# A change to a kernel

A Trainium2 kernel in raw Bass. Each change is traced through the code before it is run; then its result is given, and at the end why.

## The inputs

From the reference program:

~~~python
kernel_name = 'mk_macaron_d2_jaxref_r8_3252b5'
~~~

The reference program's inputs, by name, type and shape:

~~~text
L0_attn_x: float32 [16, 256, 128]
L0_attn_w_qkv: float32 [384, 128]
L0_attn_w_gated: float32 [128, 128]
L0_attn_w_proj: float32 [128, 128]
L0_attn_gn_weight: float32 [128]
L0_attn_gn_bias: float32 [128]
L0_ffn_rW1: float32 [128, 512]
L0_ffn_rb1: float32 [512]
L0_ffn_rW2: float32 [512, 512]
L0_ffn_rb2: float32 [512]
L0_ffn_rW3: float32 [512, 8]
L0_ffn_rb3: float32 [8]
L0_ffn_eW1: float32 [8, 128, 512]
L0_ffn_eb1: float32 [8, 512]
L0_ffn_eW2: float32 [8, 512, 128]
L0_ffn_eb2: float32 [8, 128]
L1_attn_w_qkv: float32 [384, 128]
L1_attn_w_proj: float32 [128, 128]
L1_attn_b_proj: float32 [128]
L1_ffn_wq: float32 [128, 128]
L1_ffn_wk: float32 [128, 128]
L1_ffn_wv: float32 [128, 128]
L1_ffn_wp: float32 [128, 128]
L1_ffn_wo: float32 [128, 128]
L1_ffn_ln1_g: float32 [128]
L1_ffn_ln1_b: float32 [128]
L1_ffn_ln2_g: float32 [128]
L1_ffn_ln2_b: float32 [128]
L1_ffn_sel_w: float32 [128, 32]
L1_ffn_keys: float32 [32, 128, 128]
L1_ffn_values: float32 [32, 128, 128]
~~~

## The kernel

This version passes the check below. Parts that the changes do not touch are left out, as marked.

~~~python
from contextlib import ExitStack
import numpy as np
import concourse.bass as bass
from concourse import mybir
F32 = mybir.dt.float32
F32R = mybir.dt.float32r
BF16 = mybir.dt.bfloat16
U32 = mybir.dt.uint32
I32 = mybir.dt.int32
ALU = mybir.AluOpType
ACT = mybir.ActivationFunctionType
AX = mybir.AxisListType
P = 128
B, T, C = 16, 256, 128
TT = T // P
# ... lines 16 to 19 left out
E1, TOPK = 32, 4
FILL = 8
SENT = 12
PARTS = 3
SHARE = SENT * T
# ... lines 25 to 27 left out
EPS = 1e-5
# ... lines 29 to 36 left out
        self.psum, self.filled, self.emptied, self.per, self.banks = psum, filled, emptied, per, banks
    def nth(self, item, k):
        return item[0] * self.per + k + 1
    def bank(self, item, k):
        return self.psum[:, (item[1] * self.per + k) % self.banks, :]
    def done(self, item, k):
        return self.nth(item, k) + self.banks
class Pool_:
# ... lines 45 to 51 left out
    def sb(self, name, shape, dt=F32):
        return self.ctx.enter_context(self.nc.sbuf_tensor(f"{self.tag}_{name}", shape, dt))
    def ps(self, name, shape, dt=F32):
        return self.ctx.enter_context(self.nc.psum_tensor(f"{self.tag}_{name}", shape, dt))
    def sem(self, name):
        self.sems.append(self.nc.alloc_semaphore(f"{self.tag}_{name}"))
        return self.sems[-1]
def is_first(s, at=0):
    return isinstance(s, int) and s == at
def within(s, first, last):
    return not isinstance(s, int) or first <= s <= last
def before(item, n=1):
# ... lines 64 to 66 left out
def routed_ffn(nc, tag, x_sb, k, w):
    G, GT, NB = B // 2, 4, 4
# ... lines 69 to 72 left out
    W = GT * P
    HR, KR = 4, 3
    x_g = x_sb[:, :, :].rearrange("p (g t) c -> p g t c", t=GT)
    with ExitStack() as ctx:
        a = Pool_(nc, ctx, tag)
        xn = a.sb("xn", [P, 2, GT, C])
        stats, mv = a.sb("stats", [P, GT, 6]), a.sb("mv", [P, GT, 2])
        veps, rstd = a.sb("veps", [P, GT]), a.sb("rstd", [P, GT])
# ... lines 81 to 89 left out
        mask = a.sb("mask", [P, GT, E0], BF16)
# ... lines 91 to 136 left out
        def ring(name):
            taken = a.sem(f"{name}_taken")
# ... lines 139 to 146 left out
        zero, zero_set, zero_in = a.sb("zero", [P, FILL * C]), a.sem("zero_set"), a.sem("zero_in")
# ... lines 148 to 163 left out
        def _(pe):
# ... lines 165 to 235 left out
            def count(g):
# ... lines 237 to 275 left out
            def turn_weights(g):
                pe.wait_ge(g_ready, g + 1)
                for t in range(GT):
                    EXPERT[t % 2].free(pe, "weights", (g, t))
                    whole = d[:, t * E0:(t + 1) * E0, :].rearrange("p e s -> p (e s)")
# ... lines 281 to 284 left out
            def turn_slots(q):
                ea.done(pe, "out", (q, 2))
                ev.done(pe, "out", (q, 3))
                for b in range(NB):
                    EXPERT[b % 2].free(pe, "eos", (q, b))
                    whole = eot[:, b, :, :].rearrange("p e s -> p (e s)")
# ... lines 291 to 511 left out
        def _(dve):
# ... lines 513 to 582 left out
            def place(g):
                dve.wait_ge(off_ready, g + 1)
                rv.full(dve, "count", g)
                nc.vector.tensor_tensor(pos[:, :, :], rv.bank("count", g)[:, 0:GT * E0].rearrange("p (t e) -> p t e", t=GT),
                                        off[:, :, :], ALU.add).then_inc(rv_taken, 1)
# ... lines 588 to 777 left out
        self.psum, self.filled, self.emptied, self.banks = psum, filled, emptied, banks
# ... lines 779 to 786 left out
    def bank(self, it, name):
        return self.psum[:, self._place(it, name)[1] % self.banks, :]
    def done(self, it, name):
        return self.nth(it, name) + self.banks
# ... lines 791 to 808 left out
def heads_of(v):
    def at(vm, par, t):
        whole = vm[:, par, t, :, :]
# ... lines 812 to 827 left out
    def __init__(self, psum, filled, emptied, order, banks=2):
        self.psum, self.filled, self.emptied, self.order, self.banks = psum, filled, emptied, order, banks
        self.place = {item: n for n, item in enumerate(order)}
# ... lines 831 to 833 left out
    def bank(self, name, i):
        return self.psum[:, self.place[name, i] % self.banks, :]
    def full(self, eng, name, i):
        eng.wait_ge(self.filled, self.place[name, i] + 1)
    def done(self, eng, name, i):
        eng.wait_ge(self.emptied[name], self.turn[name, i])
# ... lines 840 to 842 left out
def retention(nc, tag, x_sb, k, io):
    x_b = x_sb[:, :, :].rearrange("p (b t) c -> p b t c", t=TT)
    NS, DB, AR, SB, VB = 16, 3, 3, 5, 4
    LAST = B + 4
    with ExitStack() as ctx:
# ... lines 848 to 851 left out
        stats, mv = a.sb("stats", [P, TT, 6]), a.sb("mv", [P, TT, 2])
        veps, rstd = a.sb("veps", [P, TT]), a.sb("rstd", [P, TT])
# ... lines 854 to 874 left out
        emptied = {name: desk_taken for name in ("xt", "o", "gm", "v", "gv", "g")}
        emptied.update(q=desk_turned, k=desk_turned)
        desk = Bench(a.ps("desk", [P, 2, 512]), a.sem("desk_filled"), emptied, order)
# ... lines 878 to 885 left out
        def batch(s, lag):
# ... lines 887 to 1101 left out
        def _(dve):
# ... lines 1103 to 1112 left out
            def mask(i, r, half):
# ... lines 1114 to 1250 left out
class Distances:
# ... lines 1252 to 1255 left out
        self.loaded, self.zeroed, self.made, self.split, self.bounced, self.stacked = [a.sem(n) for n in (
            "ms_loaded", "ms_zeroed", "ms_made", "ms_split", "ms_bounced", "ms_stacked")]
    def place(self, room):
# ... lines 1259 to 1265 left out
    def zero(self, pool):
# ... lines 1267 to 1271 left out
        self.nc.tensor.matmul(bank, self.wp, self.pe, start=True, stop=True).then_inc(self.made, 1)
# ... lines 1273 to 1292 left out
def positions_weights(nc, a, io, w):
# ... lines 1294 to 1314 left out
    def split(dve):
        dve.wait_ge(w.wp_loaded, 16)
        nc.vector.tensor_copy(w.wp_parts[:, 0, :, :], w.wp[:, :, :]).then_inc(w.wp_split, 1)
        dve.wait_ge(w.wp_split, 1)
        nc.vector.tensor_tensor(w.wp_rest[:, :, :], w.wp[:, :, :], w.wp_parts[:, 0, :, :], ALU.subtract)\
            .then_inc(w.wp_split, 1)
        dve.wait_ge(w.wp_split, 2)
        nc.vector.tensor_copy(w.wp_parts[:, 1, :, :], w.wp_rest[:, :, :]).then_inc(w.wp_split, 1)
        dve.wait_ge(w.wp_split, 3)
        nc.vector.tensor_tensor(w.wp_parts[:, 2, :, :], w.wp_rest[:, :, :], w.wp_parts[:, 1, :, :], ALU.subtract)\
            .then_inc(w.wp_split, 1)
# ... lines 1326 to 1328 left out
        opening = Opening(nc, Pool_(nc, ctx, f"{tag}o"), k, w, io, None if out is None else w.room[:, 20:20 + 2 * TT, :])
# ... lines 1330 to 1336 left out
class Forerun:
    COUNT = 2
    QK, REST = (14, 27), (17, 29)
    def __init__(self, nc, a, tag, x_sb, k, io, room):
        self.nc, self.k, self.io = nc, k, io
        self.x_b = x_sb[:, :, :].rearrange("p (b t) c -> p b t c", t=TT)
        self.stats, self.mv = a.sb("stats", [P, TT, 6]), a.sb("mv", [P, TT, 2])
        self.veps, self.rstd = a.sb("veps", [P, TT]), a.sb("rstd", [P, TT])
        words = room[:, :, :].rearrange("p t c -> p (t c)")
        place = 0
# ... lines 1347 to 1460 left out
def plain_attention(nc, tag, x_sb, k, io, begun, lead, room):
    x_b = x_sb[:, :, :].rearrange("p (b t) c -> p b t c", t=TT)
# ... lines 1463 to 1468 left out
    with ExitStack() as ctx:
        a = Pool_(nc, ctx, tag)
        wo, bp = a.sb("wo", [P, C]), a.sb("bp", [P, C])
        wq, stats, mv, veps, rstd = begun.wq, begun.stats, begun.mv, begun.veps, begun.rstd
# ... lines 1473 to 1494 left out
        desk_taken, yn_ready = a.sem("desk_taken"), a.sem("yn_ready")
        emptied = {name: desk_taken for name in ("m0", "m1", "xt", "v", "qk", "yb", "o", "lxt", "lqk", "lv")}
        emptied["yt"], emptied["lqk"] = yn_ready, lead.rest1
        desk = Bench(a.ps("desk", [P, 2, 512]), a.sem("desk_filled"), emptied, order)
        ln_stats, ln_aggr, ln_veps, ln_rstd, xn_ready, rest0, part1, parts_ready, bounced, stacked = (
# ... lines 1500 to 1512 left out
        def batch(s, lag):
            return s - lag if 0 <= s - lag < B else None
        def at(s, n, slot, first=0):
            i = batch(s, slot // NS) if n == slot % NS else None
            return i if i is not None and i >= first else None
        def ahead(s, n, slot, of=2):
# ... lines 1519 to 1884 left out
        def _(pool):
# ... lines 1886 to 1896 left out
            def split_maxima(i, half):
# ... lines 1898 to 1901 left out
                whole = nm[:, half, :, :]
# ... lines 1903 to 1949 left out
            def clear_values():
                nc.gpsimd.memset(vm[:, :, :, :, :].rearrange("p v t r c -> p (v t r c)"), 0.0).then_inc(vm_zero, 1)
                pool.wait_ge(vm_zero, 1)
                whole = vm[:, :, :, :, :]
                for first in (16, 2 * C):
                    nc.gpsimd.memset(bass.AP(whole.tensor, whole.offset + first, [list(whole.ap[0]), [QUAD * C, VB * TT], [C + 1, 2],
# ... lines 1956 to 1961 left out
class Lead:
    def __init__(self, nc, a, tag, x_sb, k, w, io, src):
        self.nc, self.k, self.w, self.io, self.src = nc, k, w, io, src
        self.x_b = x_sb[:, :, :].rearrange("p (b t) c -> p b t c", t=TT)
        self.wq, self.wo, self.yn, self.turn = a.sb("wq", [P, 3, C]), a.sb("wo", [P, C]), a.sb("yn", [P, T]), a.sb("turn", [P, 2, T])
        self.pe_hi, self.pe_lo = a.sb("pe_hi", [P, T], F32R), a.sb("pe_lo", [P, T], F32R)
        self.stats, self.mv = a.sb("stats", [P, TT, 6]), a.sb("mv", [P, TT, 2])
        self.minus = a.sb("minus", [P, TT])
        self.veps, self.rstd, self.nb = [a.sb(n, [P, 2, TT]) for n in ("veps", "rstd", "nb")]
        self.xn, self.xt = a.sb("xn", [P, TT, C]), a.sb("xt", [P, T])
        self.rest = a.sb("rest", [P, 2, T])
        self.parts = a.sb("parts", [P, 2, 3, 2, T], BF16)
# ... lines 1974 to 1983 stand in the diff
    def load(self, sp):
        io = self.io
        sp.dma_start(self.wq[:, :, :], io["w4"].rearrange("p (n c) -> p n c", c=C)).then_inc(self.loaded, 16)
        sp.dma_start(self.wo[:, :], io["w4p"]).then_inc(self.loaded, 16)
        sp.dma_start(self.yn[:, :], io["pe"]).then_inc(self.loaded, 16)
        sp.dma_start(self.turn[:, :, :], io["turn"]).then_inc(self.loaded, 16)
    def write(self, sp, i):
        if i >= 1:
            sp.wait_ge(self.stacked, i * LANDED)
            sp.sem_inc(self.passed, 1)
        sp.wait_ge(self.parts_ready, i + 1)
        write_slots(sp, self.parts[:, i % 2], self.scratch[i % 2], self.bounced)
    def read(self, sp, i):
        sp.wait_ge(self.bounced, (i + 1) * BOUNCED)
        for u, dst in enumerate((self.k.qs, self.k.ks)):
            sp.dma_start(dst[0:USED, self.buffer(i), :, :].rearrange("s h t -> s (h t)"),
# ... lines 2000 to 2005 stand in the diff
        nc = self.nc
        nc.vector.memset(self.vm[:, :, :, :, :].rearrange("p a b c d -> p (a b c d)"), 0.0).then_inc(self.vm_zero, 1)
# ... lines 2008 to 2010 left out
    def measure_tokens(self, dve, i):
        nc = self.nc
        if i:
            dve.wait_ge(self.ln_minus, i)
        for t in range(TT):
            nc.vector.bn_stats(self.stats[:, t, :], self.x_b[:, i, t, :]).then_inc(self.ln_stats, 1)
        dve.wait_ge(self.ln_stats, i * TT + TT)
        nc.vector.memset(self.k.idle, 0.0)
        for t in range(TT):
            last = nc.vector.bn_aggr(self.mv[:, t, :], self.stats[:, t, :])
        last.then_inc(self.ln_aggr, 1)
    def root(self, pool, i):
        nc, k = self.nc, self.k
        pool.wait_ge(self.ln_aggr, i + 1)
# ... lines 2025 to 2031 stand in the diff
        pool.wait_ge(self.ln_veps, 2 * i + 2)
        nc.gpsimd.tensor_tensor(self.rstd[:, :, :].rearrange("p u t -> p (u t)"), self.veps[:, :, :].rearrange("p u t -> p (u t)"),
                                k.minus_half[:, 0:2 * TT], ALU.pow).then_inc(self.ln_rstd, 1)
        pool.wait_ge(self.ln_minus, i + 1)
        pool.wait_ge(self.ln_rstd, i + 1)
        nc.gpsimd.tensor_tensor(self.nb[:, :, :], self.minus[:, :].unsqueeze(1).to_broadcast([P, 2, TT]), self.rstd[:, :, :], ALU.mult)\
            .then_inc(self.ln_shift, 1)
    def normal_tokens(self, act, i):
        act.wait_ge(self.ln_shift, i + 1)
        for t in range(TT):
            self.nc.scalar.activation(self.src[:, i, t, :], self.x_b[:, i, t, :], ACT.Identity, scale=self.rstd[:, 0, t:t + 1],
                                      bias=self.nb[:, 0, t:t + 1]).then_inc(self.src_ready, 1)
    def normal_twice(self, act, i):
        act.wait_ge(self.ln_shift, i + 1)
        for t in range(TT):
            self.nc.scalar.activation(self.xn[:, t, :], self.x_b[:, i, t, :], ACT.Identity, scale=self.rstd[:, 1, t:t + 1],
                                      bias=self.nb[:, 1, t:t + 1]).then_inc(self.xn_ready, 1)
# ... lines 2049 to 2088 left out
    def third_part(self, eng, i):
        eng.wait_ge(self.part2, i + 1)
        eng.tensor_tensor(self.parts[:, i % 2, 2, :, :], self.rest[:, :, :], self.parts[:, i % 2, 1, :, :],
                                     ALU.subtract).then_inc(self.parts_ready, 1)
class Opening:
# ... lines 2094 to 2096 left out
    DISPATCHED = 16 * TT * TOPK
    def __init__(self, nc, a, k, w, io, last=None):
        self.nc, self.k, self.w, self.io, self.a = nc, k, w, io, a
        groups, room = (B - SENT) // TT, w.room
        last = a.sb("last", [P, TT * T])[:, :] if last is None else last[:, :, :].rearrange("p n c -> p (n c)")
# ... lines 2102 to 2107 left out
        self.x_in, self.rows = [a.sem(f"x_in{n}") for n in range(self.XB)], {}
        self.x2, self.x2s = a.sb("x2", [P, self.X2B, TT, C]), a.sb("x2s", [P, T])
        self.s1, self.nb = a.sb("s1", [P, TT, C]), a.sb("nb", [P, TT])
        self.stats, self.mv = a.sb("stats", [P, TT, 6]), a.sb("mv", [P, TT, 2])
        self.veps, self.rstd = a.sb("veps", [P, TT]), a.sb("rstd", [P, TT])
        self.sel, self.best = a.sb("sel", [P, TT, E1]), a.sb("best", [P, TT, 8])
# ... lines 2114 to 2130 stand in the diff
        held = [eng.alloc_register(f"{self.a.tag}_{name}{r}_{n}") for n in range(2 * QUARTET)]
        eng.load(held, self.table[0:1, part * P + r * QUARTET:part * P + (r + 2) * QUARTET])
        last = REGION - P if part == 0 else (E1 - 1) * P
        return [eng.snap(reg, donate=True, min_val=0, max_val=last) for reg in held]
    def all_sent(self, eng, batches):
        for n in range(self.X2B):
            eng.wait_ge(self.sent[n], len(range(n, batches, self.X2B)) * self.DISPATCHED)
    def load(self, sp, r):
        if r % 2 == 0:
            both = self.registers(sp, "row", r, 0)
# ... lines 2141 to 2144 left out
        sp.dma_start(self.kv[:, n, :, :], self.io[("keys", "values")[n]]).then_inc(self.fetched, 16)
    def root(self, pool, i):
        nc, k = self.nc, self.k
# ... lines 2148 to 2154 stand in the diff
        nc.gpsimd.tensor_tensor(self.veps[:, :], self.mv[:, :, 0], self.rstd[:, :], ALU.mult).then_inc(self.s1_minus, 1)
        pool.wait_ge(self.s1_minus, i + 1)
        nc.gpsimd.tensor_tensor(self.nb[:, :], self.veps[:, :], k.minus_one[:, 0:TT], ALU.mult).then_inc(self.s1_shift, 1)
    def normal(self, act, i):
        act.wait_ge(self.s1_shift, i + 1)
        if i >= self.X2B:
            act.wait_ge(self.sent[i % self.X2B], len(range(i % self.X2B, min(i, SENT), self.X2B)) * self.DISPATCHED)
        for t in range(TT):
            self.nc.scalar.activation(self.x2[:, i % self.X2B, t, :], self.s1[:, t, :], ACT.Identity, scale=self.rstd[:, t:t + 1],
                                      bias=self.nb[:, t:t + 1]).then_inc(self.x2_ready, 1)
    def turn_tokens(self, pe, i, bank):
        pe.wait_ge(self.x2_ready, i * TT + TT)
# ... lines 2167 to 2169 left out
    def tokens(self, i):
        if i < SENT:
            return self.x2s[:, :]
        g, t = divmod(i - SENT, TT)
# ... lines 2174 to 2179 left out
                                       stop=True)
        return mm
    def take_selection(self, act, i, bank):
# ... lines 2183 to 2190 stand in the diff
    def gate_best(self, dve, i):
        dve.wait_ge(self.gate_step, i * self.STEPS + 2)
        self.nc.vector.memset(self.spare[:, 0:1], 0.0)
        for t in range(TT):
            last = self.nc.vector.max(self.best[:, t, :], self.sel[:, t, :])
        last.then_inc(self.gate_step, 1)
    def gate_left(self, dve, i):
        dve.wait_ge(self.gate_step, i * self.STEPS + 3)
        self.nc.vector.memset(self.best[:, :, TOPK:8], -1.0).then_inc(self.gate_step, 1)
        dve.wait_ge(self.gate_step, i * self.STEPS + 4)
        for t in range(TT):
            last = self.nc.vector.match_replace(self.left[:, t, :], self.best[:, t, :], self.sel[:, t, :], 0.0)
        last.then_inc(self.gate_step, 1)
    def gate_kept(self, dve, i):
        dve.wait_ge(self.gate_step, i * self.STEPS + 5)
        half, first = (i - SENT) // TT, (i - SENT) % TT * TT
        self.nc.vector.tensor_tensor(self.gates[half][:, first:first + TT, :], self.sel[:, :, :], self.left[:, :, :], ALU.subtract)\
            .then_inc(self.gate_step, 2)
        dve.wait_ge(self.gate_step, (i + 1) * self.STEPS)
        dve.sem_inc(self.gates_ready, 1)
    def gate_index(self, dve, i):
        dve.wait_ge(self.gate_step, i * self.STEPS + 3)
        self.nc.vector.memset(self.spare[:, 1:2], 0.0)
        for t in range(TT):
            last = self.nc.vector.max_index(self.index[:, t, :], self.best[:, t, :], self.sel[:, t, :])
        last.then_inc(self.gate_step, 1)
    def gate_number(self, dve, i):
        dve.wait_ge(self.gate_step, i * self.STEPS + 4)
        self.nc.vector.tensor_scalar(self.half[:, i * TT:(i + 1) * TT, :], self.best[:, :, 0:TOPK], 0.5, None, ALU.mult)
        self.nc.vector.tensor_copy(self.number[:, :, :], self.index[:, :, 0:TOPK]).then_inc(self.gate_step, 1)
# ... lines 2221 to 2227 stand in the diff
                                     ALU.is_equal).then_inc(self.gate_step, 1)
    def gate_mask(self, dve, i):
        dve.wait_ge(self.gate_step, i * self.STEPS + 6)
        if i:
            dve.wait_ge(self.sums_ready, i)
        for t in range(TT):
            last = self.nc.vector.tensor_reduce(self.mask[:, t, :], self.one[:, t, :, :].rearrange("p k e -> p e k"), AX.X, ALU.max)
        last.then_inc(self.gate_step, 1)
    def count_tokens(self, pe, i, bank):
        nc, k = self.nc, self.k
# ... lines 2238 to 2274 stand in the diff
            pool.wait_ge(self.x2_ready, (i + 1) * TT)
        t, c = divmod(n, TOPK)
        self.nc.gpsimd.indirect_dma_start(self.w.slots, bass.IndirectOffsetOnAxis(ap=self.row[:, i * TT + t, c:c + 1], axis=0),
# ... lines 2278 to 2284 stand in the diff
        return self.nc.vector.tensor_tensor(self.over[:, :], bank[0:E1, 0:SHARE // P], self.k.whole[0:E1, 0:SHARE // P],
                                            ALU.is_gt)
    def sort_tiles(self, dve):
        self.nc.vector.tensor_reduce(self.count[:, :], self.over[:, :], AX.X, ALU.add).then_inc(self.table_step, 1)
    def sort_spread(self, dve):
        dve.wait_ge(self.table_step, 1)
        self.nc.vector.tensor_copy(self.spread[:, :], self.count[:, :].to_broadcast([E1, P])).then_inc(self.table_step, 1)
    def sort_ends(self, pe, bank):
        pe.wait_ge(self.table_step, 2)
        return self.nc.tensor.matmul(bank[:, 0:2 * E1], self.spread[:, :], self.ends[:, :], start=True, stop=True)
    def sort_passed(self, dve, bank):
        self.nc.vector.tensor_scalar(self.passed[:, :], bank[:, 0:E1], self.k.rank, None, ALU.is_le)
        return self.nc.vector.tensor_scalar(self.width[:, :], bank[:, E1:2 * E1], -float(P), float(SHARE), ALU.mult, ALU.add)
    def sort_first(self, dve):
        self.nc.vector.tensor_tensor(self.width[:, :], self.width[:, :], self.passed[:, :], ALU.mult).then_inc(self.table_step, 1)
        self.nc.vector.tensor_reduce(self.pair[:, 1:2], self.passed[:, :], AX.X, ALU.add)
        dve.wait_ge(self.table_step, 3)
        self.nc.vector.tensor_reduce(self.pair[:, 0:1], self.width[:, :], AX.X, ALU.add).then_inc(self.table_step, 1)
    def sort_rows(self, dve):
        dve.wait_ge(self.table_step, 4)
        self.nc.vector.tensor_scalar(self.pair[:, 0:1], self.pair[:, 0:1], self.k.start, None, ALU.add)
        self.nc.vector.tensor_scalar(self.pair[:, 1:2], self.pair[:, 1:2], float(E1 - 1), float(P), ALU.min, ALU.mult)\
            .then_inc(self.table_turn, 1)
# ... lines 2308 to 2314 left out
def relative_attention(nc, tag, x_sb, k, io, w, opening, lead=None):
    x_b = x_sb[:, :, :].rearrange("p (b t) c -> p b t c", t=TT)
# ... lines 2317 to 2321 left out
    with ExitStack() as ctx:
        a = Pool_(nc, ctx, tag)
        if lead is None:
            far.place(opening.kv[:, 0, :, :])
        led, lead = lead is not None, lead or Lead(nc, a, f"{tag}l", x_sb, k, w, io, opening.src)
        xt, src, vm, yn, turn, pe_hi, pe_lo, wo = (lead.xt, lead.src, lead.vm, lead.yn, lead.turn, lead.pe_hi, lead.pe_lo, lead.wo)
        stacked, vm_zero, pe_split = lead.stacked, lead.vm_zero, lead.pe_split
# ... lines 2329 to 2336 left out
        s1, stats3, mv3 = opening.s1, opening.stats, opening.mv
        sr = Ring(a.ps("sr", [P, SB, 512]), a.sem("sr_filled"), a.sem("sr_emptied"), NR, SB)
        tr = [Ring(a.ps(f"tr{e}", [P, 1, 512]), a.sem(f"tr{e}_filled"), a.sem(f"tr{e}_emptied"), NR // 2, 1)
              for e in range(2)]
        y_ps = a.ps("y", [P, 512])
        desk = Desk(a.ps("desk", [P, 1, 512]), a.sem("desk_filled"), a.sem("desk_emptied"),
                    [("count", 5, SENT), ("counts", B + 1, 1), ("table", B + 2, 1), ("rz", 3, B), ("v", 1, B), ("o", 3, B),
                     ("ends", B + 1, 1), ("xt", 0, B), ("qk", 0, B), ("x2t", 3, B),
# ... lines 2345 to 2352 stand in the diff
        minus = free[:, 4 * BAND + 4 * T:4 * BAND + 6 * T].rearrange("p (n k) -> p n k", n=SB)
        slide = nc.dram_tensor(f"{tag}_slide", (2, TT, P, BAND + 1), F32, kind="Internal").ap()
        rr = free[:, 4 * BAND + 6 * T:4 * BAND + 6 * T + RAW * T].rearrange("p (n t) -> p n t", n=RAW)
        band_out, slid_in = [[a.sem(f"{n}{u}") for u in range(2)] for n in ("band_out", "slid_in")]
        s1_stats, s1_aggr, s1_shift, x2_ready = opening.s1_stats, opening.s1_aggr, opening.s1_shift, opening.x2_ready
# ... lines 2358 to 2365 left out
        def relating(it, n, ahead=AHEAD):
# ... lines 2367 to 2373 left out
        def kept(e):
            return e[0] < B - 1
# ... lines 2376 to 2392 left out
        def placed(it):
            return it[0] - 5 if 0 <= it[0] - 5 < SENT else None
# ... lines 2395 to 2401 left out
        def _(sp):
            def shift(i, hs):
# ... lines 2404 to 2416 left out
                whole = slide[u]
# ... lines 2418 to 2450 left out
        def _(pe):
# ... lines 2452 to 2500 left out
            def values(b, r):
                for e in range(2):
                    pe.wait_ge(tr[e].emptied, tr[e].done(b, 2 * r + 1))
                if r == 0 and later_than(b, 1):
                    pe.wait_ge(yn_ready, b[0])
# ... lines 2506 to 2511 left out
                mm.then_inc(av_done, 1)
            def small(it, n):
                b, e = new(it), finish(it)
                if n == 3 and e:
                    pe.wait_ge(rz8_ready, e[0] + 1)
# ... lines 2517 to 2521 left out
                if n == VALUES - 3 and prep(it):
                    lead.project_values(pe, prep(it)[0], fill(it, "v")).then_inc(desk.filled, 1)
# ... lines 2524 to 2529 stand in the diff
                    mm.then_inc(desk.filled, 1)
                if n == AT["xt"] and b:
                    pe.wait_ge(lead.xn_ready, b[0] * TT + TT)
# ... lines 2533 to 2535 left out
                if n == AT["x2t"] and e and kept(e):
                    opening.turn_tokens(pe, e[0], fill(it, "x2t")).then_inc(desk.filled, 1)
                if n == AT["sel"] and e and kept(e):
                    opening.select(pe, e[0], fill(it, "sel")).then_inc(desk.filled, 1)
                if n == 11 and it[0] == 0 and not led:
                    far.product(pe, ur_ps[:, 0, :])
                if n == 0 and placed(it) is not None:
                    opening.count_tokens(pe, placed(it), fill(it, "count")).then_inc(desk.filled, 1)
# ... lines 2544 to 2589 left out
        def _(act):
# ... lines 2591 to 2595 left out
            def taken(it, name):
# ... lines 2597 to 2673 left out
        def _(dve):
            dve.sem_inc(tr[0].emptied, 1)
            def maxima(b, n):
                dve.wait_ge(sr.filled, sr.nth(b, n))
                t, hs = n % 2, n - n % 2 + 1
                if slides(hs):
                    e = nth_slid(b, hs)
                    nc.vector.tensor_reduce(nm[:, n % SB, 0:1], sr.bank(b, n)[:, 0:T], AX.X, ALU.max, negate=True)
                    if t == 0:
                        dve.wait_ge(slid_in[e % 2], 16 * (e // 2 + 1))
                    nc.vector.tensor_tensor_reduce(minus[:, n % SB, :], sr.bank(b, n)[:, T:2 * T], slid[:, e % 2, t, :], -1.0, 3.0e38,
                                                   ALU.add, ALU.min, accum_out=nm[:, n % SB, 1:2]).then_inc(nm_ready, 1)
                    return
                nc.vector.tensor_reduce(nm[:, n % SB, :], sr.bank(b, n).rearrange("p (x s) -> p x s", x=2), AX.X,
                                        ALU.max, negate=True).then_inc(nm_ready, 1)
            def rotate(b, hs):
                n, o = nth_unit(b, hs), nth_plain(b, hs)
                dve.wait_ge(ur_filled, n + 1)
                if o >= 2:
                    dve.wait_ge(rr_ready, o - 1)
                nc.vector.tensor_tensor(tmp[:, o % 2, :, :], ur_ps[:, n % 2, :].rearrange("p (u t) -> p u t", u=2),
                                        turn[:, :, :], ALU.mult).then_inc(ur_turned, 1)
# ... lines 2696 to 2698 left out
                if e >= 2:
                    dve.wait_ge(band_out[e % 2], 16 * (e // 2))
                nc.vector.tensor_copy(band[:, e % 2, 0, :], ur_ps[:, n % 2, 0:BAND]).then_inc(ur_turned, 1)
# ... lines 2702 to 2714 stand in the diff
                    lead.third_part(nc.vector, 1)
                if b and n == 14:
                    lead.third_part(nc.vector, b[0])
                if n == 12 and it[0] == 0 and not led:
# ... lines 2719 to 2725 stand in the diff
                if n in GATES and 0 <= it[0] - 4 < SENT:
                    GATES[n](dve, it[0] - 4)
                if n in KEPT and SENT <= it[0] - 4 < B - 1:
# ... lines 2729 to 2750 left out
                if e:
                    i, par = e
                    if n == 1:
                        dve.wait_ge(sr.emptied, sr.done(e, NR - 1))
                        nc.vector.reciprocal(rz[:, :, :], zs[:, par, :, :]).then_inc(rz_ready, 1)
                        dve.wait_ge(rz_ready, i + 1)
                        nc.vector.tensor_copy(rz8[:, :, :, :], rz[:, :, :].unsqueeze(3).to_broadcast([P, TT, H, HD]))\
                            .then_inc(rz8_ready, 1)
                    if n == VALUES - 3:
                        dve.wait_ge(av_done, (i + 1) * QUAD)
                        dve.wait_ge(desk.emptied, desk.done(it, "rz"))
                        nc.vector.tensor_tensor(yn[:, :], y_ps[:, 0:T], rzb[:, :], ALU.mult).then_inc(yn_ready, 1)
                    if n == 6:
# ... lines 2764 to 2769 stand in the diff
                        dve.wait_ge(desk.emptied, desk.done(it, "o"))
                        if i:
                            dve.wait_ge(s1_shift, i)
                        for t in range(TT):
                            nc.vector.bn_stats(stats3[:, t, :], s1[:, t, :]).then_inc(s1_stats, 1)
                        dve.wait_ge(s1_stats, i * TT + TT)
                        nc.vector.memset(k.idle, 0.0)
# ... lines 2777 to 2788 stand in the diff
                        if is_first(b[0]):
                            lead.scale(dve)
                    if n == 8 and is_first(b[0]):
                        dve.wait_ge(lead.ln_shift, 1)
                        lead.clear(dve)
            def rotated(it, n):
                b, hs = relating(it, n)
                if b is not None and slides(hs):
# ... lines 2797 to 2799 left out
            def step(it):
                for n in range(NR):
                    rotated(it, n)
                    if attend(it):
                        maxima(attend(it), n)
                    b, m = turning(it, n)
                    if b is not None and not acts(m):
# ... lines 2807 to 2812 stand in the diff
            def add_forms(b, hs):
                o = nth_plain(b, hs)
                if o >= RAW:
                    pool.wait_ge(rr_lo_ready, o - RAW + 1)
                pool.wait_ge(ur_turned, b[0] * H + hs + 1)
                nc.gpsimd.tensor_tensor(rr[:, o % RAW, :], tmp[:, o % 2, 0, :], tmp[:, o % 2, 1, :], ALU.add)\
                    .then_inc(rr_ready, 1)
            def rest_of_terms(b, hs):
                o = nth_plain(b, hs)
                pool.wait_ge(rr_hi_ready, o + 1)
                nc.gpsimd.tensor_tensor(rr_lo[:, o % RRS, :], rr[:, o % RAW, :], rr_hi[:, o % RRS, :], ALU.subtract)\
# ... lines 2824 to 2831 stand in the diff
                    opening.send(pool, it[0] - 6, n // 2 + 2)
                if b:
                    if n == AT["ln"]:
# ... lines 2835 to 2847 left out
            if not led:
                far.zero(pool)
            run(step, shared)
def mixture(nc, tag, x_sb, k, w, opening, then=None, out=None):
    GB = 8
    ROUNDS = TILES // QUARTET
    XB, YB, W = opening.XB, 6, QUARTET * P
    LATE = B - 1
# ... lines 2856 to 2859 left out
    HB, KB, OUT_LAG, KEYS = 2, 3, 2, 3
    with ExitStack() as ctx:
        a = Pool_(nc, ctx, tag)
        a.sems, opening.a.sems = opening.a.sems, []
# ... lines 2864 to 2870 left out
        kept, gate, yt = a.sb("kept", [P, KB, W]), a.sb("gate", [P, KB, W]), a.sb("yt", [P, W])
# ... lines 2872 to 3052 left out
        def _(dve):
            def take_x(r):
# ... lines 3055 to 3057 left out
                nc.vector.tensor_scalar(xt[:, r % 2, :], turned_ps[r % 2], w.ln[:, 2:3], w.ln[:, 3:4], ALU.mult, ALU.add)\
# ... lines 3059 to 3069 left out
            def mix(i):
                for c in range(TOPK):
                    for t in range(TT):
                        n = i * TT + t
                        if c == 0:
                            dve.wait_ge(fetched[n % GB], 16 * TOPK * (n // GB + 1))
                        if c:
                            dve.wait_ge(mixed, i * TT * TOPK + (c - 1) * TT + t + 1)
                        nc.vector.scalar_tensor_tensor(x_t[:, n, :], back[:, n % GB, c, :], opening.half[:, n, c:c + 1], x_t[:, n, :],
                                                       ALU.mult, ALU.add).then_inc(mixed, 1)
# ... lines 3080 to 3086 stand in the diff
                if r in SPLITS:
                    split(SPLITS[r])
                if r == 0:
                    nc.vector.tensor_copy(expert[:, :], k.expert)
            def split(g):
                dve.wait_ge(opening.gates_ready, (g + 1) * GROUP // TT)
                nc.vector.tensor_copy(high[:, :, :], opening.gates[g]).then_inc(gate_split, 1)
                dve.wait_ge(gate_split, 4 * g + 1)
                nc.vector.tensor_copy(parts[:, g, :, 0:E1], high[:, :, :])
                nc.vector.tensor_tensor(rest[:, :, :], opening.gates[g], high[:, :, :], ALU.subtract).then_inc(gate_split, 1)
                dve.wait_ge(gate_split, 4 * g + 2)
                nc.vector.tensor_copy(middle[:, :, :], rest[:, :, :]).then_inc(gate_split, 1)
                dve.wait_ge(gate_split, 4 * g + 3)
                nc.vector.tensor_copy(parts[:, g, :, E1:2 * E1], middle[:, :, :])
                nc.vector.tensor_tensor(parts[:, g, :, 2 * E1:3 * E1], rest[:, :, :], middle[:, :, :], ALU.subtract).then_inc(gate_split, 1)
                dve.wait_ge(gate_split, 4 * g + 4)
# ... lines 3103 to 3182 left out
    at = 2 * P + CAP + 2 * E0 + E1
    k.offset, k.start = table[:, at:at + E1], table[:, at + E1:at + E1 + 1]
    k.whole = table[:, at + E1 + 1:at + E1 + 1 + SHARE // P]
# ... lines 3186 to 3188 left out
    k.tri_bf, k.ones_bf = bf[:, 0:P], bf[:, P:2 * P]
    k.eps, k.minus_half, k.minus_one = half[:, 0:8], half[:, 8:16], half[:, 16:24]
# ... lines 3191 to 3347 left out
~~~

## The check

Each version is built for the chip and then run in the instruction-level simulator with its race detector on. The run must end, and the outputs must be finite and agree with the reference within bounds. A version can fail by a data race, a semaphore race, a deadlock, NaN or inf, wrong values, a read of memory that it has not written, or a refusal by the build. The simulator fills memory that was never written with NaN and refuses most reads of bytes that still belong to an earlier tile.

## Change 1, to the kernel above

~~~diff
--- before.py
+++ after.py
@@ -1974,10 +1974,10 @@
         self.vm = a.sb("vm", [P, 2, TT, QUAD, C])
         self.scratch = nc.dram_tensor(f"{tag}_scratch", (2, 2, 6, P, T), BF16, kind="Internal").ap()
         (self.loaded, self.wq_scaled, self.vm_zero, self.pe_split, self.ln_stats, self.ln_aggr, self.ln_veps, self.ln_rstd,
-         self.ln_minus, self.ln_shift, self.src_ready, self.xn_ready, self.part1, self.rest1, self.part2, self.parts_ready, self.bounced, self.stacked, self.passed) = [
+         self.ln_minus, self.ln_shift, self.src_ready, self.xn_ready, self.part1, self.rest1, self.part2, self.parts_ready, self.bounced, self.stacked, self.passed, self.wo_halved) = [
              a.sem(n) for n in (
                  "loaded wq_scaled vm_zero pe_split ln_stats ln_aggr ln_veps ln_rstd ln_minus ln_shift src_ready xn_ready "
-                 "part1 rest1 part2 parts_ready bounced stacked passed").split()]
+                 "part1 rest1 part2 parts_ready bounced stacked passed wo_halved").split()]
         self.loads = 16 * 4
     def buffer(self, i):
         return (i + 1) % 2
@@ -2000,6 +2000,7 @@
                          self.scratch[i % 2, u].rearrange("n (d h) t -> (n d) (h t)", h=H)).then_inc(self.stacked, 16)
     def scale(self, dve):
         dve.wait_ge(self.loaded, self.loads)
+        self.nc.vector.tensor_scalar(self.wo[:, :], self.wo[:, :], 0.5, None, ALU.mult).then_inc(self.wo_halved, 1)
         self.nc.vector.tensor_scalar(self.wq[:, 0, :], self.wq[:, 0, :], float(np.float32(HD ** -0.5)), None, ALU.mult)\
             .then_inc(self.wq_scaled, 1)
     def clear(self, dve):
@@ -2025,7 +2026,7 @@
         if i:
             pool.wait_ge(self.src_ready, i * TT)
             pool.wait_ge(self.xn_ready, i * TT)
-        nc.gpsimd.tensor_tensor(self.veps[:, 0, :], self.mv[:, :, 1], k.eps[:, 0:TT], ALU.add).then_inc(self.ln_veps, 1)
+        nc.gpsimd.tensor_scalar(self.veps[:, 0, :], self.mv[:, :, 1], 4.0, 4.0 * EPS, ALU.mult, ALU.add).then_inc(self.ln_veps, 1)
         nc.gpsimd.tensor_scalar(self.veps[:, 1, :], self.mv[:, :, 1], 1.0 + EPS, EPS * EPS, ALU.mult, ALU.add)\
             .then_inc(self.ln_veps, 1)
         nc.gpsimd.tensor_tensor(self.minus[:, :], self.mv[:, :, 0], k.minus_one[:, 0:TT], ALU.mult).then_inc(self.ln_minus, 1)
@@ -2114,17 +2115,18 @@
         self.half, self.row = w.half, w.row
         self.index, self.number = a.sb("index", [P, TT, 8], U32), a.sb("number", [P, TT, TOPK])
         self.one = a.sb("one", [P, TT, TOPK, E1])
-        self.mask, self.sums = a.sb("mask", [P, TT, E1], BF16), a.sb("sums", [P, E1], BF16)
-        self.place, self.at = a.sb("place", [P, TT, E1]), a.sb("at", [P, TT, TOPK])
+        self.masks = a.sb("masks", [P, TT + 2, E1], BF16)
+        self.mask = self.masks[:, 1:TT + 1, :]
+        self.offs = a.sb("offs", [P, E1], BF16)
         self.over, self.count = a.sb("over", [E1, SHARE // P]), a.sb("count", [E1, 1])
         self.spread, self.ends = a.sb("spread", [E1, P], BF16), a.sb("ends", [E1, 2 * E1], BF16)
         self.passed, self.width = a.sb("passed", [P, E1]), a.sb("width", [P, E1])
         self.pair, self.table = a.sb("pair", [P, 2]), a.sb("table", [1, 2 * P], I32)
         self.spare = a.sb("spare", [P, 2])
         (self.s1_stats, self.s1_aggr, self.s1_veps, self.s1_rstd, self.s1_minus, self.s1_shift, self.x2_ready, self.gate_step,
-         self.mask_ready, self.counted, self.sums_ready, self.place_step, self.row_ready, self.table_step, self.table_turn,
+         self.sums_ready, self.offs_ready, self.row_ready, self.table_step, self.table_turn,
          self.table_ready, self.fetched, self.gates_ready) = [a.sem(n) for n in (
-             "s1_stats s1_aggr s1_veps s1_rstd s1_minus s1_shift x2_ready gate_step mask_ready counted sums_ready place_step row_ready "
+             "s1_stats s1_aggr s1_veps s1_rstd s1_minus s1_shift x2_ready gate_step sums_ready offs_ready row_ready "
              "table_step table_turn table_ready fetched gates_ready").split()]
         self.sent = [a.sem(f"sent{n}") for n in range(self.X2B)]
     def registers(self, eng, name, r, part):
@@ -2148,7 +2150,7 @@
         pool.wait_ge(self.s1_aggr, i + 1)
         if i:
             pool.wait_ge(self.x2_ready, i * TT)
-        nc.gpsimd.tensor_tensor(self.veps[:, :], self.mv[:, :, 1], k.eps[:, 0:TT], ALU.add).then_inc(self.s1_veps, 1)
+        nc.gpsimd.tensor_scalar(self.veps[:, :], self.mv[:, :, 1], 1.0, 0.25 * EPS, ALU.mult, ALU.add).then_inc(self.s1_veps, 1)
         pool.wait_ge(self.s1_veps, i + 1)
         nc.gpsimd.tensor_tensor(self.rstd[:, :], self.veps[:, :], k.minus_half[:, 0:TT], ALU.pow).then_inc(self.s1_rstd, 1)
         pool.wait_ge(self.s1_rstd, i + 1)
@@ -2183,8 +2185,8 @@
         if i:
             act.wait_ge(self.gate_step, (i - 1) * self.STEPS + (4 if i - 1 < SENT else self.STEPS))
         return self.nc.scalar.activation(self.sel[:, :, :].rearrange("p t e -> p (t e)"), bank[:, 0:TT * E1], ACT.Exp, scale=-1.0)
-    def gate_sum(self, dve, i):
-        self.nc.vector.tensor_scalar(self.sel[:, :, :], self.sel[:, :, :], 1.0, None, ALU.add).then_inc(self.gate_step, 1)
+    def gate_sum(self, eng, i):
+        eng.tensor_scalar(self.sel[:, :, :], self.sel[:, :, :], 1.0, None, ALU.add).then_inc(self.gate_step, 1)
     def gate_inverse(self, dve, i):
         dve.wait_ge(self.gate_step, i * self.STEPS + 1)
         self.nc.vector.reciprocal(self.sel[:, :, :], self.sel[:, :, :]).then_inc(self.gate_step, 1)
@@ -2221,7 +2223,7 @@
     def gate_one(self, dve, i):
         dve.wait_ge(self.gate_step, i * self.STEPS + 5)
         if i:
-            dve.wait_ge(self.counted, 2 * i)
+            dve.wait_ge(self.row_ready, i)
         numbers = self.k.iota32.unsqueeze(1).to_broadcast([P, TT * TOPK, E1])
         self.nc.vector.tensor_tensor(self.one[:, :, :, :].rearrange("p t k e -> p (t k) e"), numbers,
                                      self.number[:, :, :].rearrange("p t k -> p (t k)").unsqueeze(2).to_broadcast([P, TT * TOPK, E1]),
@@ -2238,37 +2240,34 @@
         pe.wait_ge(self.gate_step, (i + 1) * self.STEPS)
         if i:
             pe.wait_ge(self.sums_ready, i)
+        else:
+            pe.wait_ge(self.offs_ready, 1)
         for t in range(TT):
             out = bank[:, t * E1:(t + 1) * E1]
+            nc.tensor.matmul(out, k.ones_bf, self.offs[:, :], start=True, stop=False)
             if i:
-                nc.tensor.matmul(out, k.ones_bf, self.sums[:, :], start=True, stop=False)
+                nc.tensor.matmul(out, k.ones_bf, self.sums(i), start=False, stop=False)
             if t:
-                nc.tensor.matmul(out, k.ones_bf, self.mask[:, 0, :], start=(i == 0), stop=False)
-            mm = nc.tensor.matmul(out, k.tri_bf, self.mask[:, t, :], start=(i == 0 and t == 0), stop=True)
+                nc.tensor.matmul(out, k.ones_bf, self.mask[:, 0, :], start=False, stop=False)
+            mm = nc.tensor.matmul(out, k.tri_bf, self.mask[:, t, :], start=False, stop=True)
         return mm
-    def place_tokens(self, dve, i, bank):
-        return self.nc.vector.tensor_tensor(self.place[:, :, :], bank[:, 0:TT * E1].rearrange("p (t e) -> p t e", t=TT),
-                                            self.k.offset.unsqueeze(1).to_broadcast([P, TT, E1]), ALU.add)
+    def scale_offsets(self, dve):
+        self.nc.vector.tensor_scalar(self.offs[:, :], self.k.offset, 1.0 / P, None, ALU.mult).then_inc(self.offs_ready, 1)
+    def place_chosen(self, dve, i, bank):
+        for t in range(TT):
+            last = self.nc.vector.tensor_tensor(self.one[:, t, :, :], bank[:, t * E1:(t + 1) * E1].unsqueeze(1).to_broadcast([P, TOPK, E1]),
+                                                self.one[:, t, :, :], ALU.mult)
+        return last
+    def sums(self, i):
+        return self.masks[:, (TT + 1) * (i % 2), :]
     def sum_masks(self, dve, i):
-        nc = self.nc
-        if i == 0:
-            nc.vector.tensor_tensor(self.sums[:, :], self.mask[:, 0, :], self.mask[:, 1, :], ALU.add).then_inc(self.sums_ready, 1)
-            return
-        nc.vector.tensor_tensor(self.mask[:, 0, :], self.mask[:, 0, :], self.mask[:, 1, :], ALU.add).then_inc(self.place_step, 1)
-        dve.wait_ge(self.place_step, i)
-        nc.vector.tensor_tensor(self.sums[:, :], self.sums[:, :], self.mask[:, 0, :], ALU.add).then_inc(self.sums_ready, 1)
-    def place_chosen(self, dve, i):
-        for t in range(TT):
-            last = self.nc.vector.tensor_tensor(self.one[:, t, :, :], self.one[:, t, :, :],
-                                                self.place[:, t, :].unsqueeze(1).to_broadcast([P, TOPK, E1]), ALU.mult)
-        last.then_inc(self.counted, 1)
-    def place_sum(self, dve, i):
-        dve.wait_ge(self.counted, 2 * i + 1)
-        self.nc.vector.tensor_reduce(self.at[:, :, :].rearrange("p t k -> p (t k)"), self.one[:, :, :, :].rearrange("p t k e -> p (t k) e"), AX.X, ALU.add)\
-            .then_inc(self.counted, 1)
-    def place_row(self, dve, i):
-        dve.wait_ge(self.counted, 2 * i + 2)
-        self.nc.vector.tensor_copy(self.row[:, i * TT:(i + 1) * TT, :], self.at[:, :, :]).then_inc(self.row_ready, 1)
+        taken = self.masks[:, 1:TT + 1, :] if i == 0 else self.masks[:, 0:TT + 1, :] if i % 2 == 0 else self.masks[:, 1:TT + 2, :]
+        with self.nc.allow_low_precision(reason="whole numbers of at most two per batch"):
+            self.nc.vector.tensor_reduce(self.sums(i + 1), taken.rearrange("p n e -> p e n"), AX.X, ALU.add).then_inc(self.sums_ready, 1)
+    def place_rows(self, dve, i):
+        with self.nc.allow_low_precision(reason="a sum with one term that is not zero, a whole number"):
+            self.nc.vector.tensor_reduce(self.row[:, i * TT:(i + 1) * TT, :].rearrange("p t k -> p (t k)"),
+                                         self.one[:, :, :, :].rearrange("p t k e -> p (t k) e"), AX.X, ALU.add).then_inc(self.row_ready, 1)
     def send(self, pool, i, n):
         if n == 0:
             pool.wait_ge(self.row_ready, i + 1)
@@ -2278,7 +2277,7 @@
                                           self.x2[:, i % self.X2B, t, :], None).then_inc(self.sent[i % self.X2B], 16)
     def sort_counts(self, pe, bank):
         pe.wait_ge(self.sums_ready, SENT)
-        return self.nc.tensor.matmul(bank[0:E1, 0:SHARE // P], self.sums[:, :], self.k.ones_bf[:, 0:SHARE // P], start=True,
+        return self.nc.tensor.matmul(bank[0:E1, 0:SHARE // P], self.sums(SENT), self.k.ones_bf[:, 0:SHARE // P], start=True,
                                      stop=True)
     def sort_over(self, dve, bank):
         self.nc.vector.tensor_copy(self.ends[:, :], self.k.ends)
@@ -2345,8 +2344,8 @@
                      ("sel", 3, B)], 1)
         AT = {"xt": 8, "qk": 10, "x2t": 12, "sel": 14, "src": 11, "ln": 3}
         ur_ps, ur_filled, ur_turned, ur_moved = a.ps("ur", [P, 2, 512]), a.sem("ur_filled"), a.sem("ur_turned"), a.sem("ur_moved")
-        nm_ready, av_done, rz_ready, rz8_ready, yn_ready, rr_ready, rr_hi_ready, rr_lo_ready = [a.sem(n) for n in (
-            "nm_ready av_done rz_ready rz8_ready yn_ready rr_ready rr_hi_ready rr_lo_ready").split()]
+        nm_ready, av_done, rz_ready, rz8_ready, yn_ready, rr_ready, rr_hi_ready, rr_lo_ready, x_moved = [a.sem(n) for n in (
+            "nm_ready av_done rz_ready rz8_ready yn_ready rr_ready rr_hi_ready rr_lo_ready x_moved").split()]
         free = opening.kv[:, 1, :, :].rearrange("p e c -> p (e c)")
         band = free[:, 0:4 * BAND].rearrange("p (n t j) -> p n t j", n=2, t=TT)
         slid = free[:, 4 * BAND:4 * BAND + 4 * T].rearrange("p (n t k) -> p n t k", n=2, t=TT)
@@ -2524,6 +2523,8 @@
                 if n == VALUES - 1 and e:
                     out = fill(it, "o")
                     pe.wait_ge(yn_ready, e[0] + 1)
+                    if is_first(e[0]):
+                        pe.wait_ge(lead.wo_halved, 1)
                     for t in range(TT):
                         mm = nc.tensor.matmul(out[:, t * P:(t + 1) * P], yn[:, t * P:(t + 1) * P], wo[:, :],
                                               start=True, stop=True)
@@ -2702,13 +2703,12 @@
             GATES = {5: opening.gate_inverse, 6: opening.gate_best, 9: opening.gate_index, 10: opening.gate_number, 12: opening.gate_one,
                      14: opening.gate_mask}
             KEPT = {5: opening.gate_inverse, 6: opening.gate_best, 9: opening.gate_left, 10: opening.gate_kept}
-            PLACES = {6: opening.place_chosen, 9: opening.sum_masks, 10: opening.place_sum,
-                      11: opening.place_row}
+            PLACES = {5: opening.sum_masks, 8: opening.place_rows}
             def small(it, n):
                 b, p, e = new(it), prep(it), finish(it)
                 if n == 1 and placed(it) is not None:
                     dve.wait_ge(desk.filled, desk.nth(it, "count"))
-                    opening.place_tokens(dve, placed(it), desk.bank(it, "count")).then_inc(desk.emptied, 1)
+                    opening.place_chosen(dve, placed(it), desk.bank(it, "count")).then_inc(desk.emptied, 1)
                 if b and n == 11:
                     lead.rest_of_heads(dve, b[0], desk.bank(it, "qk")).then_inc(desk.emptied, 1)
                 if led and p and n == 1 and p[0] == 1:
@@ -2719,7 +2719,7 @@
                     far.cut(dve, ur_ps[:, 0, :])
                 i = placed(it)
                 if i is not None:
-                    if n == 6:
+                    if n == 8:
                         dve.wait_ge(desk.emptied, desk.done(it, "count"))
                     if n in PLACES:
                         PLACES[n](dve, i)
@@ -2764,6 +2764,7 @@
                         dve.wait_ge(desk.filled, desk.nth(it, "o"))
                         if i:
                             dve.wait_ge(x2_ready, i * TT)
+                            dve.wait_ge(x_moved, i)
                         nc.vector.tensor_tensor(s1[:, :, :].rearrange("p t c -> p (t c)"), desk.bank(it, "o")[:, 0:T],
                                                 src[:, i, :, :].rearrange("p t c -> p (t c)"), ALU.add).then_inc(desk.emptied, 1)
                     if n == 7:
@@ -2777,12 +2778,6 @@
                         for t in range(TT):
                             last = nc.vector.bn_aggr(mv3[:, t, :], stats3[:, t, :])
                         last.then_inc(s1_aggr, 1)
-                    if n == 9:
-                        nc.vector.scalar_tensor_tensor(x_b[:, i, :, :], s1[:, :, :], 0.5, x_b[:, i, :, :],
-                                                       ALU.mult, ALU.add)
-                    if n == 15 and kept(e):
-                        dve.wait_ge(desk.emptied, desk.done(it, "sel"))
-                        opening.gate_sum(dve, i)
                 if b:
                     if n == AT["ln"]:
                         lead.measure_tokens(dve, b[0])
@@ -2807,6 +2802,7 @@
                         take_turned(dve, b, m, nc.vector.tensor_copy)
                     small(it, n)
             dve.wait_ge(k.loaded, k.loaded_count)
+            opening.scale_offsets(dve)
             run(step, rotated)
         @block.gpsimd
         def _(pool):
@@ -2824,8 +2820,15 @@
                     .then_inc(rr_lo_ready, 1)
             def small(it, n):
                 b, p, e = new(it), prep(it), finish(it)
+                last = it[0] - 4
+                if n == 2 and 0 <= last < B - 1:
+                    pool.wait_ge(desk.emptied, desk.done((it[0] - 1, (it[0] - 1) % 2), "sel"))
+                    opening.gate_sum(nc.gpsimd, last)
                 if e and n == 7 and kept(e):
                     opening.root(pool, e[0])
+                if e and n == 13:
+                    pool.wait_ge(opening.s1_aggr, e[0] + 1)
+                    nc.gpsimd.tensor_tensor(x_b[:, e[0], :, :], x_b[:, e[0], :, :], s1[:, :, :], ALU.add).then_inc(x_moved, 1)
                 if n in (12, 14) and placed(it) is not None:
                     opening.send(pool, placed(it), (n - 12) // 2)
                 if n in range(0, 12, 2) and 0 <= it[0] - 6 < SENT:
@@ -3080,7 +3083,7 @@
             def late(r):
                 if r == 5:
                     dve.wait_ge(side_taken, SELECT)
-                    opening.gate_sum(dve, LATE)
+                    opening.gate_sum(nc.vector, LATE)
                 steps = {6: (opening.gate_inverse, opening.gate_best), 7: (opening.gate_left,), 8: (opening.gate_kept,)}
                 for step in steps.get(r, ()):
                     step(dve, LATE)
~~~

### Trace

1. The diff, in order.
- `Lead`: new semaphore `wo_halved`; `scale` halves `wo` in place; `root` makes `veps[:, 0]` as 4·var + 4·EPS.
- `Opening.__init__`: `masks` [P, 4, E1] BF16, with `mask` a view of slots 1..2; `offs` [P, E1] BF16; `sums`, `place` and `at` go. `mask_ready`, `counted` and `place_step` go, `offs_ready` comes.
- `Opening.root`: 0.25·EPS. `gate_sum` takes an engine. `gate_one` waits on `row_ready`.
- `count_tokens`: a matmul on `offs` opens each group. `place_chosen` reads PSUM, `sum_masks` alternates slots, `place_rows` reduces straight into `row`. `sort_counts` reads `sums(SENT)`.
- `relative_attention`: `x_moved`; PE waits on `wo_halved`; PLACES moves to n = 5 and 8; the `x_b` update and `gate_sum` move from DVE to Pool; `scale_offsets` runs first on DVE.
- `mixture`: `gate_sum(nc.vector, LATE)`.

2. Arithmetic of the halving. `src` was (x − m)(var + EPS)^−½. With (4var + 4EPS)^−½ it is half of that, and `nb` is built from the same `rstd`, so the shift is halved too. The product with halved `wo` is half. Hence `s1` is half its old value and `x_b + s1` replaces `x_b + 0.5*s1`. Its variance is a quarter, so 0.25·EPS gives the same `x2` up to rounding. `rstd[:, 1]` for `xn` is untouched. In the printed lines `src` is read only into `s1`.

3. Is `wo` loaded before it is scaled, and scaled before use? `dve.wait_ge(self.loaded, self.loads)` covers 64, all four loads. PE waits `pe.wait_ge(lead.wo_halved, 1)` at the first `e`, before its matmul. `scale` must run exactly once; the multiplication of `wq` in the same function already requires this. Where a led run calls it is left out, but the same call brings both. This closes.

4. Mask slots. `sums(i)` is slot 0 for even i and slot 3 for odd i.
- i = 0: slots 1..2 go to slot 3.
- i = 1: `masks[:, 1:TT + 2, :]` is 1..3, which contains `sums(1)`; the output is slot 0.
- i = 2: slots 0..2 go to slot 3.
- i = 11: slots 1..3 go to slot 0, and `sums(12)` is slot 0, which `sort_counts` reads after `sums_ready` 12.

No output lies in its input, and slot 0 is never read before i = 1 writes it. Per-partition sums are at most 24, exact in BF16.

5. Hazards on those slots. `count_tokens(i)` reads mask and `sums(i)` at step i+5, n = 0. DVE waits `desk.filled` at n = 1, so `sum_masks(i)` at n = 5 overwrites `sums(i−1)` only after its matmuls. `gate_mask(i+1)` at n = 14 waits `sums_ready` i+1, so mask is not overwritten under the reduction. The same wait, one batch earlier, orders the read of `sums(i)` after its write. Closed.

6. The new PSUM groups. For t = 0 the order is offs (start), sums, tri. For t = 1, start clears the bank's bits, while t = 0 is complete; the Trainium skill's PSUM page says that bits, not data, are cleared. Every later matmul of t = 1 names the same 32 columns and adds. This is sound. `offs` is awaited at i = 0 and never rewritten.

7. Is the offset exact in BF16 after 1/128? The table's contents are left out. `sort_passed` uses SHARE per expert, which points to bases e·3072; /128 gives 24e, at most 744 = 8·93, exact. An offset of e·3072 − 1 would not be exact. Which holds depends on whether `tri_bf` is strict, and that is not printed. This remains a risk rather than a finding.

8. `place_chosen`: in0 is PSUM, in1 is SBUF `one`, so one PSUM input on VectorE. The output equals in1 with the same pattern. `gate_mask`'s read of `one` precedes it through `gate_step`, PE and `desk.filled`. `place_rows` at n = 8 waits `desk.emptied` for the count item, which the last of the two instructions raises. `row` receives a single nonzero whole number per sum. Its dtype is left out; the reduction is inside `allow_low_precision`. `gate_one(i)` at step i+4, n = 12 waits `row_ready` i, raised at n = 8 of that step; no cycle.

9. `x_b` on Pool. At n = 13 Pool waits `s1_aggr` e+1. DVE raised it after waiting `desk.emptied` and `s1_stats`, so the `s1` write has landed. The next `s1` write waits `x_moved` i in addition to `x2_ready`. For i = 1, Pool has done e = 0 at n = 13 of the preceding step, before DVE's n = 6. The earlier readers of `x_b[:, i]`, DVE's bn_stats and ScalarE's two activations, lie upstream of `s1`. Both operands are SBUF, legal for GpSimd. Cross-block use of `x_b` rests on the block's end, which is not printed.

10. `gate_sum` on Pool. At step i+4, n = 2 it waits the `sel` item of the preceding step, whose e is i. That is ScalarE's write of `sel`. `gate_inverse` at n = 5 waits i·STEPS + 1. The operand is SBUF and the tensor_scalar form is legal. i runs 0..14, and LATE is done on DVE after them.

11. Can Pool's increment of `gate_step` come before `gate_mask(i−1)`'s? Seven increments per batch are sum, inverse, best, index, number, one, mask. ScalarE's `sel` for i waits only (i−1)·STEPS + 4, so it does not cover number, one and mask. If Pool ran early, `count_tokens(i−1)`'s wait on i·STEPS could be met by the wrong increment. What else orders it? `gate_mask(i−1)` is at DVE step i+3, n = 14. Pool's `add_forms` waits `ur_turned`, which DVE's rotations raise; a rotation at step i+4, n = 0 or 1 comes after that `gate_mask` in DVE's FIFO. ScalarE's exponentials need `nm_ready` from `maxima`, and `maxima(15)` also follows small(14). The position of ScalarE's `taken` for `sel`, the order in `shared` and which heads slide are left out. For i − 1 ≥ SENT the wait is the full STEPS. For i ≤ 12 heads are still being attended, so these chains exist, but their exact places are not visible.

12. Deadlock check. Pool n = 2 needs ScalarE's `sel`, which needs `gate_index(i−1)` at n = 9 one step earlier. DVE n = 5 needs Pool n = 2. Pool n = 12 `send` needs `row_ready` from DVE n = 8 of the same step. Pool n = 13 needs `s1_aggr` from around n = 7. All edges point backward in program position. The removed DVE wait on the `sel` item is subsumed by the `gate_step` wait in `gate_inverse`.

13. Weighing. No certain fault shows on the printed lines. First among the possible ones is a semaphore race on `gate_step` (step 11), then inexact offsets (step 7). The riskiest new access is Pool's read of `s1`, closed by `pool.wait_ge(opening.s1_aggr, e[0] + 1)` with `dve.wait_ge(x_moved, i)`. The forecast is a pass, with the `gate_step` order as the main doubt.

Verdict before the run: it passes the check (chance of passing: 70 in 100).

### Result

The version passed the check. It also gave the right result on a Trainium2 chip.

## Why change 1 passed

A near version deadlocked:

~~~text
DeadlockException: Deadlock detected!
simulate(): machine quiescent with 21 timeline(s) still parked — deadlock:
  core 0 I-34798: parked on SemWait { wait: SyncWait { sync_type: semaphore, id: 186, ant_name: Some("f6a_ur_turned"), wait_mode: sem_ge_imm, wait_value: Some(58), wait_reg: None }, receive_overhead_ns: 0 }
  core 0 I-36385: parked on SemWait { wait: SyncWait { sync_type: semaphore, id: 146, ant_name: Some("f6o_offs_ready"), wait_mode: sem_ge_imm, wait_value: Some(1), wait_reg: None }, receive_overhead_ns: 29 }
[cut]
~~~

From that version to this one:

~~~diff
--- before.py
+++ after.py
@@ -2784,5 +2784,4 @@
                         if is_first(b[0]):
                             lead.scale(dve)
-                            opening.scale_offsets(dve)
                     if n == 8 and is_first(b[0]):
                         dve.wait_ge(lead.ln_shift, 1)
@@ -2804,4 +2803,5 @@
                     small(it, n)
             dve.wait_ge(k.loaded, k.loaded_count)
+            opening.scale_offsets(dve)
             run(step, rotated)
         @block.gpsimd
~~~

One place that is easy to break is the one increment of `offs_ready`. `count_tokens` at i = 0 has `pe.wait_ge(self.offs_ready, 1)` before the first matmul on `self.offs`. Only `scale_offsets` raises that semaphore. In this version DVE issues `opening.scale_offsets(dve)` right after `dve.wait_ge(k.loaded, k.loaded_count)` and before `run(step, rotated)`, under no condition, so every call of `relative_attention` raises its opening's semaphore once.

The near version put the call beside `lead.scale(dve)` under `is_first(b[0])`. Its run ended with I-36385 parked on `f6o_offs_ready`, wait value 1: the single increment had not come. Likely that is the wait in `count_tokens`; the message names no engine. Likely also the instance is one with `led` true, where an earlier block has begun the lead and the loop offers no batch 0 as new; `new(it)` and that earlier call are left out. `lead.scale` belongs to the lead and may run there, but `offs` belongs to the opening. The wait of I-34798 on `f6a_ur_turned` is likely a consequence, since DVE stops behind the missing count.

The rule comes from the code and the message: a semaphore wait needs an increment on every path that reaches it.

The chip run was right too.

The trace in hindsight. The forecast was right. The trace closed reads and writes of `offs` in step 6 ("`offs` is awaited at i = 0 and never rewritten") but did not ask whether `scale_offsets` runs when `led` is true, likely the case in which the near version stopped; step 1 only noted that it "runs first on DVE". Step 12 closed the deadlock question without that edge.

The result settles the offsets of step 7 for these inputs, and the checker raised no `gate_step` race for step 11. Why that order holds stays with left-out lines. Steps 3, 7, 8, 9 and 11 each named lines that are not printed.

To carry over. When a one-time preparation with its own semaphore is added to a block that can start with work already begun elsewhere, check that the increment is issued on the led path as well as on the other.
